# Pool engine in the attention phase: ordering its setup of the key tiles' constant rows against its partial-sum work

A Trainium2 kernel in raw Bass, reviewed for correctness before it was run.

## The reference

~~~python
import numpy as np
import jax
import jax.numpy as jnp
def _softmax(x, axis=-1):
    return jax.nn.softmax(x, axis=axis)
def _gelu(x):
    return jax.nn.gelu(x, approximate=True)
def _silu(x):
    return jax.nn.silu(x)
def _sigmoid(x):
    return jax.nn.sigmoid(x)
def _layernorm(x, axis=-1, eps=1e-05):
    m = jnp.mean(x, axis=axis, keepdims=True)
    v = jnp.var(x, axis=axis, keepdims=True)
    return (x - m) / jnp.sqrt(v + eps)
def _scatter_add(tgt, idx, src, axis=0):
    return tgt.at[idx].add(src)
def _segment_sum(src, seg, n):
    return jax.ops.segment_sum(src, seg, n)
kernel_name = 'mk_cond_seq_d1_seqx_r2_d9c5c8'
def setup_inputs(seed: int=0):
    np.random.seed(seed)
    _w = jnp.asarray
    def _rec_inputs():
        import jax
        import jax.numpy as jnp
        _rk = jax.random.key(seed)
        x = 7.22e-05 + 1 * jax.random.normal(jax.random.fold_in(_rk, 1), (2, 2048, 512), jnp.float32)
        _lenS = 2048 - jax.random.randint(jax.random.fold_in(_rk, 7), (2,), 0, max(1, 2048 // 4) + 1, jnp.int32)
        _lenS2 = 2048 - jax.random.randint(jax.random.fold_in(_rk, 8), (2,), 0, max(1, 2048 // 4) + 1, jnp.int32)
        cond_1024 = 0.00782532 + 1.00527 * jax.random.normal(jax.random.fold_in(_rk, 11), (2, 512), jnp.float32)
        return (x, cond_1024)
    x, cond_1024 = _rec_inputs()
    def _L0_cond_setup():
        import jax, jax.numpy as jnp
        import numpy as np
        H = 512
        NH = 16
        DH = H // NH
        MLP = 4 * H
        EPS = 1e-05
        def _ln(x):
            m = jnp.mean(x, axis=-1, keepdims=True)
            v = jnp.mean((x - m) ** 2, axis=-1, keepdims=True)
            return (x - m) * jax.lax.rsqrt(v + EPS)
        def _modulate(x, shift, scale):
            return x * (1.0 + scale[:, None, :]) + shift[:, None, :]
        key = jax.random.key(seed)
        ks = jax.random.split(key, 12)
        s = 1.0 / np.sqrt(H)
        inp = {'x': jax.random.normal(ks[0], (8, 512, H), jnp.float32), 'c': jax.random.normal(ks[1], (8, H), jnp.float32), 'Wc': jax.random.normal(ks[2], (H, 6 * H), jnp.float32) * s, 'bc': jnp.zeros((6 * H,), jnp.float32), 'Wq': jax.random.normal(ks[3], (H, H), jnp.float32) * s, 'bq': jnp.zeros((H,), jnp.float32), 'Wk': jax.random.normal(ks[4], (H, H), jnp.float32) * s, 'bk': jnp.zeros((H,), jnp.float32), 'Wv': jax.random.normal(ks[5], (H, H), jnp.float32) * s, 'bv': jnp.zeros((H,), jnp.float32), 'Wo': jax.random.normal(ks[6], (H, H), jnp.float32) * s, 'bo': jnp.zeros((H,), jnp.float32), 'W1': jax.random.normal(ks[7], (H, MLP), jnp.float32) * s, 'b1': jnp.zeros((MLP,), jnp.float32), 'W2': jax.random.normal(ks[8], (MLP, H), jnp.float32) * (1.0 / np.sqrt(MLP)), 'b2': jnp.zeros((H,), jnp.float32)}
        return inp
    _L0_cond_all = _L0_cond_setup()
    _L0_cond_in = {k: v for k, v in _L0_cond_all.items() if k in ('Wc', 'bc', 'Wq', 'bq', 'Wk', 'bk', 'Wv', 'bv', 'Wo', 'bo', 'W1', 'b1', 'W2', 'b2')}
    del _L0_cond_all
    return {'x': x, 'cond_1024': cond_1024, 'L0_cond_Wc': _L0_cond_in['Wc'], 'L0_cond_bc': _L0_cond_in['bc'], 'L0_cond_Wq': _L0_cond_in['Wq'], 'L0_cond_bq': _L0_cond_in['bq'], 'L0_cond_Wk': _L0_cond_in['Wk'], 'L0_cond_bk': _L0_cond_in['bk'], 'L0_cond_Wv': _L0_cond_in['Wv'], 'L0_cond_bv': _L0_cond_in['bv'], 'L0_cond_Wo': _L0_cond_in['Wo'], 'L0_cond_bo': _L0_cond_in['bo'], 'L0_cond_W1': _L0_cond_in['W1'], 'L0_cond_b1': _L0_cond_in['b1'], 'L0_cond_W2': _L0_cond_in['W2'], 'L0_cond_b2': _L0_cond_in['b2']}
def reference(x, cond_1024, L0_cond_Wc, L0_cond_bc, L0_cond_Wq, L0_cond_bq, L0_cond_Wk, L0_cond_bk, L0_cond_Wv, L0_cond_bv, L0_cond_Wo, L0_cond_bo, L0_cond_W1, L0_cond_b1, L0_cond_W2, L0_cond_b2):
    import jax
    import jax.numpy as jnp
    def _L0_cond_ref(x, c, Wc, bc, Wq, bq, Wk, bk, Wv, bv, Wo, bo, W1, b1, W2, b2):
        import jax, jax.numpy as jnp
        import numpy as np
        H = 512
        NH = 16
        DH = H // NH
        MLP = 4 * H
        EPS = 1e-05
        def _ln(x):
            m = jnp.mean(x, axis=-1, keepdims=True)
            v = jnp.mean((x - m) ** 2, axis=-1, keepdims=True)
            return (x - m) * jax.lax.rsqrt(v + EPS)
        def _modulate(x, shift, scale):
            return x * (1.0 + scale[:, None, :]) + shift[:, None, :]
        B, S, _ = x.shape
        c6 = jax.nn.silu(c) @ Wc + bc
        sh_msa, sc_msa, g_msa, sh_mlp, sc_mlp, g_mlp = jnp.split(c6, 6, axis=-1)
        xm = _modulate(_ln(x), sh_msa, sc_msa)
        q = (xm @ Wq + bq).reshape(B, S, NH, DH)
        k = (xm @ Wk + bk).reshape(B, S, NH, DH)
        v = (xm @ Wv + bv).reshape(B, S, NH, DH)
        q = q / DH
        w = jnp.einsum('bqhc,bkhc->bhqk', q, k)
        w = jax.nn.softmax(w, axis=-1)
        y = jnp.einsum('bhqk,bkhc->bqhc', w, v).reshape(B, S, H)
        x = x + g_msa[:, None, :] * (y @ Wo + bo)
        xm2 = _modulate(_ln(x), sh_mlp, sc_mlp)
        h = jax.nn.gelu(xm2 @ W1 + b1, approximate=False)
        x = x + g_mlp[:, None, :] * (h @ W2 + b2)
        return x
    x = _L0_cond_ref(x, cond_1024, L0_cond_Wc, L0_cond_bc, L0_cond_Wq, L0_cond_bq, L0_cond_Wk, L0_cond_bk, L0_cond_Wv, L0_cond_bv, L0_cond_Wo, L0_cond_bo, L0_cond_W1, L0_cond_b1, L0_cond_W2, L0_cond_b2)
    return x
_drawn_inputs = setup_inputs
def setup_inputs(seed=0):
    import zlib
    import numpy as np
    out = dict(_drawn_inputs(seed))
    spreads = {'L0_cond_bc': (0.0, 0.1),
     'L0_cond_bq': (0.0, 0.8),
     'L0_cond_bk': (0.0, 0.8),
     'L0_cond_bv': (0.0, 0.1),
     'L0_cond_bo': (0.0, 0.1),
     'L0_cond_b1': (0.0, 0.1),
     'L0_cond_b2': (0.0, 0.1)}
    factors = {'L0_cond_Wq': 4.643, 'L0_cond_Wk': 4.55}
    for name, (base, spread) in spreads.items():
        noise = np.random.default_rng([zlib.crc32(name.encode()), seed]).standard_normal(out[name].shape)
        drawn = base * np.exp(spread * noise) if base else spread * noise
        out[name] = jnp.asarray(drawn.astype(out[name].dtype))
    for name, factor in factors.items():
        out[name] = (out[name] * factor).astype(out[name].dtype)
    return out
~~~

## The kernel before

This version failed with a data race:

~~~text
RaceCondition: Serialization hazard (Pool instruction with Q7 core 0 writing SBUF partitions 96-111 then Pool instruction with Q7 core 6 writing SBUF partitions 96-111): the earlier instruction is Pool instruction #23 and engine Pool is only synchronized with Pool instructions through #20 when the current instruction issues; two Q7 cores both reading, or both writing, the same 16 SBUF partitions at the same time can corrupt data and hang the Pool engine (seen on trn2 hardware). Make the Pool engine wait for the earlier instruction's completion before it issues the current one.
Earlier instruction:
I-3990 :  PL Memset out=[dt.float32@ks3_set+196608:[[2048, 1], [1, 2048]]] mode=Const constant=1065353216  update:S[ones_row]++1
Current instruction:
I-3992 :  PL TensorTensor wait:S[p_done]>=6 out=[dt.float32@low_sum_set:[[4096, 128], [1, 1024]]] in=[dt.float32@probs_set:[[10240, 128], [1, 1024]], dt.float32@probs_set+2048:[[10240, 128], [1, 1024]]] op=AluOpType.add  update:S[low_ready]++1
~~~

Parts that the change does not touch are left out, as marked.

~~~python
import concourse.bass as bass
from concourse import mybir
from contextlib import ExitStack
F32 = mybir.dt.float32
F32R = mybir.dt.float32r
ALU = mybir.AluOpType
ACT = mybir.ActivationFunctionType
AX = mybir.AxisListType
P = 128
B, S, H = 2, 2048, 512
NH = 16
DH = H // NH
MLP = 4 * H
EPS = 1e-5
KT = H // P
HPG = P // DH
G = NH // HPG
TOK = 512
TT = TOK // P
NBLK = B * S // TOK
BPB = S // TOK
NKT = S // P
MT = MLP // P
STACK = 3 * DH
Q_PARTS, K_PARTS = (0, 0, 1), (0, 1, 0)
N_IT = B * G * BPB
N_MAX = BPB * HPG * TT
CHUNK = TOK // P
N_SC = HPG * NKT
N_TILES = N_IT * NKT
N_BLOCKS = N_TILES // 2
N_QUADS = N_TILES // 4
QPI = NKT // 4
LAST_QUAD = N_QUADS - QPI
RING = 5
LEAD, BEFORE = 12, 3
ROW_BC, ROW_BQ, ROW_BK, ROW_BV, ROW_B1, ROW_C = 0, 6 * KT, 7 * KT, 8 * KT, 9 * KT, 9 * KT + MT
ROWS = ROW_C + B * KT
SCALE_MSA, SHIFT_MSA, SCALE_MLP, SHIFT_MLP = 0, KT, 2 * KT, 3 * KT
G_MSA, GBO, G_MLP, GB2 = range(4)
class Space:
    def __init__(self, nc, ctx, name):
        self.parts = ctx.enter_context(nc.sbuf_tensor(f"{name}_parts", [P, KT, TOK], F32R))
        size = KT * TOK * 4
        self.plain = nc.alloc_sbuf_tensor_at(f"{name}_plain", [P, KT, TOK], F32, offset=nc.sbuf_base - size)
class Shared:
    def __init__(self, nc, ctx):
        def sb(name, shape):
            return ctx.enter_context(nc.sbuf_tensor(name, shape, F32))
# ... lines 50 to 56 left out
        self.q_parts = nc.dram_tensor("q_parts", [B * G, P, 2, S], F32, kind="Internal").ap()
        self.k_parts = nc.dram_tensor("k_parts", [B * G, P, 2, S], F32, kind="Internal").ap()
        self.v_rows = nc.dram_tensor("v_rows", [B * S, H], F32, kind="Internal").ap()
        self.inv_rows = nc.dram_tensor("inv_rows", [HPG, TOK], F32, kind="Internal").ap()
        self.y_cols = nc.dram_tensor("y_cols", [B * G, P, S], F32, kind="Internal").ap()
class Late:
    def __init__(self, nc, ctx):
        def sb(name, shape, dt=F32):
            return ctx.enter_context(nc.sbuf_tensor(name, shape, dt))
# ... lines 66 to 76 left out
def project(nc, sh, late, x, c, Wc, bc, Wq, bq, Wk, bk, Wv, bv, b1, bo, b2):
    with ExitStack() as ctx:
        def sb(name, shape, dt=F32):
            return ctx.enter_context(nc.sbuf_tensor(name, shape, dt))
        def pb(name, shape):
            return ctx.enter_context(nc.psum_tensor(name, shape, F32))
        def sem(name):
            return ctx.enter_context(nc.semaphore(name))
# ... lines 85 to 134 left out
        PER_BLOCK = 2 * G + TT
        N_QK = 2 * G
        PARTS = (0, 1, 3, 4, 2, 5)
        RESULTS = (0, 1, 2, 3, 4, 6, 8)
        ROWS_AT = {(1, 0): 2, (1, 4): 3, (2, 0): 4, (3, 0): 5}
        RESULT_AT = {(1, 2): (2, 0), (1, 6): (3, 0), (2, 2): (4, 0), (2, 5): (4, 1), (3, 2): (5, 0), (3, 5): (5, 1)}
        LAST_RESULT = 8
        EARLY = [(0, n) for n in range(N_MAX)] + [(1, 0), (1, 1), "row"] + [(1, n) for n in range(2, LEAD)]
        EARLY_ROW = EARLY.index("row")
# ... lines 144 to 433 left out
                    pe.matmul(bank, hi_l(t), hi_r(t), start=(t == 0), stop=False)
                    pe.matmul(bank, hi_l(t), lo_r(t), start=False, stop=False)
                    last = pe.matmul(bank, lo_l(t), hi_r(t), start=False, stop=(t == KT - 1))
                last.then_inc(mm_done, 1)
            def products(k, q, ms):
                for m in ms:
                    pe.wait_ge(mm_taken, PER_BLOCK * k + m + 1)
                    pe.wait_ge(w_split[m % 2 if m < N_QK else 2], 1)
                    bank = mm_bank[m % 4][:, :]
                    if m < N_QK:
                        n, g = m % 2, m // 2
                        three(bank, lambda t: w_hi[:, n, t, g * P:(g + 1) * P], lambda t: w_lo[:, n, t, g * P:(g + 1) * P],
                              lambda t: xm_hi[:, q, t, :], lambda t: xm_lo[:, q, t, :])
                    else:
                        s = m - N_QK
                        three(bank, lambda t: xm_hi[:, q, t, s * P:(s + 1) * P], lambda t: xm_lo[:, q, t, s * P:(s + 1) * P],
                              lambda t: w_hi[:, 2, t, :], lambda t: w_lo[:, 2, t, :])
            def early(n):
                if n < 2:
                    pe.wait_ge(g_taken, LAST_RESULT)
                else:
                    pe.wait_ge(em_taken, n - 1)
                if n == EARLY_ROW:
                    pe.wait_ge(early_neg, 1)
                    pe.transpose(m_bank[n % 2][0:HPG * TT, 0:P], late.neg_max[:, :], sh.ident[:, :]).then_inc(em_done, 1)
                    return
                i, j = EARLY[n]
                c, h, s = j // (HPG * TT), j // TT % HPG, j % TT
                if j == 0:
                    pe.wait_ge(qm_early[i], 16 * 3)
                if j % (HPG * TT) == 0 and i == 0:
                    pe.wait_ge(km_early[c], 16 * 3)
                pe.matmul(m_bank[n % 2][:, :], qm[i][0:STACK, h, s * P:(s + 1) * P], km[c][0:STACK, h, :],
                          start=True, stop=True).then_inc(em_done, 1)
            def body(k, q, has_next):
                pe.wait_ge(xm_split, 2 + KT * (k + 1))
                for m in range(PER_BLOCK):
                    products(k, q, (m,))
                    if has_next and m == N_QK // 2 - 1:
                        transposes(k + 1, 1 - q)
                    if (k, m) in ROWS_AT:
                        part_rows(ROWS_AT[k, m])
                    if (k, m) in RESULT_AT:
                        e, b = RESULT_AT[k, m]
                        part_columns(e) if e < 4 else part_wide(e, b)
                    for n in early_at.get((k, m), ()):
                        early(n)
            pe.wait_ge(silu_ready, 1)
            part_rows(0)
            pe.wait_ge(select_ready, 1)
            part_columns(0)
            part_rows(1)
            part_columns(1)
            transposes(0, 0)
            for k in range(NBLK):
                body(k, k % 2, k < NBLK - 1)
def due_quad(b):
    return (b - 3) // 2 if b >= 3 and b % 2 == 1 else None
class MaxRing:
    BANKS = 4
    def __init__(self):
        uses = []
        for i in range(N_IT):
            for s in range(N_MAX):
                j, n = (i + 1, s + LEAD) if s + LEAD < N_MAX else (i + 2, s + LEAD - N_MAX)
                if j < N_IT:
                    uses.append(("max", j, n))
                if s == N_MAX - LEAD + BEFORE - 1 and i + 1 < N_IT:
                    uses.append(("row", i + 1))
                b, within = divmod(N_SC * i + s, 2 * HPG)
                if within == 2 * HPG - 1 and due_quad(b) is not None and due_quad(b) <= LAST_QUAD:
                    uses.append(("sum", due_quad(b)))
        self.bank, self.count, self.free_after = {}, {}, {}
        counts = {"vector": 0, "scalar": 0}
        after = []
        for at, use in enumerate(uses):
            reader = "scalar" if use[0] == "sum" else "vector"
            counts[reader] += 1
            self.bank[use], self.count[use] = at % self.BANKS, counts[reader]
            after.append((reader, counts[reader]))
            self.free_after[use] = after[at - self.BANKS] if at >= self.BANKS else None
def attend(nc, sh, late, x, Wo, W1):
    with ExitStack() as ctx:
        def sb(name, shape, dt=F32):
            return ctx.enter_context(nc.sbuf_tensor(name, shape, dt))
        def pb(name, shape):
            return ctx.enter_context(nc.psum_tensor(name, shape, F32))
        def sem(name):
            return ctx.enter_context(nc.semaphore(name))
        km_space, qm_space = maxima_spaces(sh, late)
        km, qm = [t.parts for t in km_space], [t.parts for t in qm_space]
        ks = [late.space[4].parts] + [sb(f"ks{c}", [STACK + 1, HPG, TOK], F32R) for c in range(1, BPB)]
        qs = [late.space[3].parts, sb("qs1", [STACK + 1, HPG, TOK], F32R)]
        vs = sb("vs", [P, NKT, P])
        probs = sb("probs", [P, RING, HPG, TOK])
        low_sum = sb("low_sum", [P, 4, 2, TOK])
        high_sum = sb("high_sum", [P, 2, 2, TOK])
        part_max, neg_max, neg_max_row = late.part_max, late.neg_max, late.neg_max_row
        y_buf = sb("y_buf", [P, TOK])
        d_raw, inv = sb("d_raw", [P, QPI, TOK]), sb("inv", [P, TOK])
        d_small, d_total = sb("d_small", [P, QPI, HPG * TOK // P]), sb("d_total", [P, HPG * TOK // P])
        inv_small = sb("inv_small", [P, HPG * TOK // P])
        s_bank = [pb(f"s_bank{n}", [P, TOK]) for n in range(3)]
        y_bank = pb("y_bank", [P, TOK])
        m_bank = [pb(f"m_bank{n}", [P, TOK]) for n in range(MaxRing.BANKS)]
        ring = MaxRing()
        km_in = [sem(f"km_in{c}") for c in range(BPB)]
        ks_in = [sem(f"ks_in{c}") for c in range(BPB)]
        v_in = [sem(f"v_in{c}") for c in range(BPB)]
        qm_in = [sem(f"qm_in{u}") for u in range(2)]
        qs_in = [sem(f"qs_in{u}") for u in range(2)]
        row_in = [sem(f"row_in{u}") for u in range(2)]
        ones_row = sem("ones_row")
        s_done, p_done, av_done, d_done = sem("s_done"), sem("p_done"), sem("av_done"), sem("d_done")
        low_ready, high_step, last_low_ready = sem("low_ready"), sem("high_step"), sem("last_low_ready")
        y_taken, d_taken, y_normed, inv_ready = sem("y_taken"), sem("d_taken"), sem("y_normed"), sem("inv_ready")
        last_normed = sem("last_normed")
        d_moved, d_summed, small_ready = sem("d_moved"), sem("d_summed"), sem("small_ready")
        inv_stored, inv_in, y_stored = sem("inv_stored"), sem("inv_in"), sem("y_stored")
        m_done, m_taken, neg_ready = sem("m_done"), sem("m_taken"), sem("neg_ready")
        wo_in, next_in = sem("wo_in"), sem("next_in")
        def low_heads(c):
            return slice(0, 2) if c % 2 == 0 else slice(2, 4)
        def high_heads(c):
            return slice(2, 4) if c % 2 == 0 else slice(0, 2)
        def lows(c, n):
            return (low_ready, 2 * c + n) if c < LAST_QUAD else (last_low_ready, 2 * (c - LAST_QUAD) + n)
        def low_slot_free(c, half):
            return c - 1 + half if c % 2 == 0 else c - 1
        block = ctx.enter_context(nc.Block())
        @block.sync
        def _(sp):
            def load_km(group, c):
                load_stacked(sp, km[c], sh.k_parts, K_PARTS, group, c * TOK, km_in[c])
            def load_ks(group, c):
                load_stacked(sp, ks[c], sh.k_parts, K_PARTS, group, c * TOK, ks_in[c])
            def load_v(group, c):
                row, col = group // G * S + c * TOK, group % G * P
                sp.dma_start(vs[:, c * CHUNK:(c + 1) * CHUNK, :],
                             sh.v_rows[row:row + TOK, col:col + P].rearrange("(t p) n -> p t n", p=P)).then_inc(v_in[c], 16)
            def load_qm(i):
                load_stacked(sp, qm[i % 2], sh.q_parts, Q_PARTS, i // BPB, i % BPB * TOK, qm_in[i % 2])
            def load_qs(i):
                load_stacked(sp, qs[i % 2], sh.q_parts, Q_PARTS, i // BPB, i % BPB * TOK, qs_in[i % 2])
            def load_row(i):
                sp.wait_ge(m_taken, ring.count["row", i])
                sp.dma_start(qs[i % 2][STACK:STACK + 1, :, :].rearrange("a h n -> a (h n)").bitcast(F32),
                             neg_max_row[:, :].bitcast(F32)).then_inc(row_in[i % 2], 16)
            def iteration(i):
                group, qt = i // BPB, i % BPB
                more_groups = group + 1 < B * G
                if i + 2 < N_IT:
                    if i:
                        sp.wait_ge(m_done, ring.count["max", i, N_MAX - 1])
                    load_qm(i + 2)
                if i + 1 < N_IT:
                    if i:
                        sp.wait_ge(s_done, N_SC * i)
                    load_qs(i + 1)
                for c in range(BPB - 1 if qt == BPB - 1 else BPB):
                    if qt == BPB - 2 and more_groups:
                        sp.wait_ge(m_done, ring.count["max", i + 1, HPG * TT * (c + 1) - 1])
                        load_km(group + 1, c)
                    if qt == BPB - 1 and more_groups:
                        sp.wait_ge(s_done, N_SC * i + HPG * CHUNK * (c + 1))
                        load_ks(group + 1, c)
                        sp.wait_ge(av_done, NKT * i + CHUNK * (c + 1))
                        load_v(group + 1, c)
                if i + 1 < N_IT:
                    load_row(i + 1)
                if qt == BPB - 1 and more_groups:
                    c = BPB - 1
                    sp.wait_ge(s_done, N_SC * (i + 1))
                    load_ks(group + 1, c)
                    sp.wait_ge(av_done, NKT * (i + 1))
                    load_v(group + 1, c)
            load_v(0, 0)
            for c in range(1, BPB):
                load_ks(0, c)
                load_v(0, c)
            sp.dma_start(late.wo[:, :, :], Wo.rearrange("(t p) n -> p t n", p=P)).then_inc(wo_in, 16)
            for i in range(N_IT - 1):
                iteration(i)
            sp.wait_ge(m_done, ring.count["max", N_IT - 1, N_MAX - 1])
            for c in range(BPB):
                cols = slice(c * MLP // 4, (c + 1) * MLP // 4)
                sp.dma_start(km_space[c].plain[:, :, :], W1[:, cols].rearrange("(t p) n -> p t n", p=P)).then_inc(next_in, 16)
            sp.wait_ge(y_stored, 16 * ((G - 1) * BPB + 1))
            sp.dma_start(qm_space[0].plain[:, :, :], sh.y_cols[0:G, :, 0:TOK].rearrange("g p n -> p g n")).then_inc(next_in, 16)
            sp.dma_start(qm_space[1].plain[:, :, :], x[0, 0:TOK, :].rearrange("(t p) d -> p t d", p=P)).then_inc(next_in, 16)
            sp.wait_ge(next_in, 16 * (BPB + 2))
            sp.wait_ge(wo_in, 16)
            sp.wait_ge(y_stored, 16 * N_IT)
        @block.gpsimd
        def _(pool):
            for s in (*km_in, *qm_in, qs_in[0], ks_in[0]):
                pool.sem_inc(s, 16 * 3)
            pool.sem_inc(row_in[0], 16)
            for c in range(1, BPB):
                pool.memset(ks[c][STACK:STACK + 1, :, :].bitcast(F32), 1.0).then_inc(ones_row, 1)
            def low(c, half):
                first = 4 * c + 2 * half
                hs = low_heads(c)
                if c >= 2:
                    pool.wait_ge(d_done, low_slot_free(c, half))
                pool.wait_ge(p_done, HPG * (first + 1) + hs.stop)
                pool.tensor_tensor(low_sum[:, (2 * c + half) % 4, :, :], probs[:, first % RING, hs, :],
                                   probs[:, (first + 1) % RING, hs, :], ALU.add).then_inc(low_ready, 1)
            def high_first(c):
                hs = high_heads(c)
                if c >= 2:
                    pool.wait_ge(d_done, c - 1)
                pool.wait_ge(p_done, HPG * (4 * c + 1) + hs.stop)
                pool.tensor_tensor(high_sum[:, c % 2, :, :], probs[:, 4 * c % RING, hs, :],
                                   probs[:, (4 * c + 1) % RING, hs, :], ALU.add).then_inc(high_step, 1)
            def high_more(c, r):
                hs = high_heads(c)
                pool.wait_ge(p_done, HPG * (4 * c + r) + hs.stop)
                pool.wait_ge(high_step, 3 * c + r - 1)
                pool.tensor_tensor(high_sum[:, c % 2, :, :], high_sum[:, c % 2, :, :],
                                   probs[:, (4 * c + r) % RING, hs, :], ALU.add).then_inc(high_step, 1)
            def normalise(i):
                pool.wait_ge(y_taken, i + 1)
                pool.wait_ge(inv_in, 16 * (i + 1))
                pool.tensor_tensor(y_buf[:, :], y_buf[:, :], inv[:, :], ALU.mult).then_inc(y_normed, 1)
            for c in range(N_QUADS):
                if c >= QPI and c % QPI == QPI - 1:
                    normalise(c // QPI - 1)
                if c < LAST_QUAD:
                    low(c, 0)
                high_first(c)
                high_more(c, 2)
                high_more(c, 3)
                if c < LAST_QUAD:
                    low(c, 1)
        @block.scalar
        def _(act):
            def take_y(i):
                act.wait_ge(av_done, NKT * (i + 1))
                if i:
                    act.wait_ge(y_stored, 16 * i)
                act.activation(y_buf[:, :], y_bank[:, :], ACT.Copy).then_inc(y_taken, 1)
            def take_sum(c):
                act.wait_ge(d_done, c + 1)
                if c >= QPI and c % QPI == 0:
                    act.wait_ge(d_moved, 16 * c)
                act.activation(d_raw[:, c % QPI, :], m_bank[ring.bank["sum", c]][:, :], ACT.Copy).then_inc(d_taken, 1)
            def take_last_sums():
                act.wait_ge(d_done, N_QUADS)
                act.wait_ge(d_moved, 16 * LAST_QUAD)
                act.activation(d_raw[:, 0, :], m_bank[ring.bank["sum", LAST_QUAD]][:, :], ACT.Copy).then_inc(d_taken, 1)
            def move_sums(i):
                act.wait_ge(d_taken, QPI * (i + 1))
                if i:
                    act.wait_ge(small_ready, i)
                for q in range(QPI):
                    act.dma_start(d_small[:, q, :], d_raw[0:P:DH, q, :]).then_inc(d_moved, 16)
            def store_inv(i):
                act.wait_ge(small_ready, i + 1)
                if i:
                    act.wait_ge(inv_in, 16 * i)
                act.dma_start(sh.inv_rows, inv_small[:, :]).then_inc(inv_stored, 16)
            def load_inv(i):
                act.wait_ge(inv_stored, 16 * (i + 1))
                if i:
                    act.wait_ge(y_normed, i)
                act.dma_start(inv[:, :], sh.inv_rows.rearrange("h (a n) -> h a n", a=1).broadcast_to([HPG, DH, TOK])).then_inc(inv_in, 16)
            def store_y(i):
                group, tok = i // BPB, i % BPB * TOK
                if i < N_IT - 1:
                    act.wait_ge(y_normed, i + 1)
                else:
                    act.wait_ge(last_normed, 1)
                act.dma_start(sh.y_cols[group, :, tok:tok + TOK], y_buf[:, :]).then_inc(y_stored, 16)
            def slot_free(tile):
                c, r = tile // 4, tile % 4
                act.wait_ge(av_done, tile + 1)
                if r != 1:
                    act.wait_ge(*lows(c, 1 + r // 2))
                    act.wait_ge(high_step, 3 * c + max(r, 1))
            for i in range(N_IT):
                for t in range(NKT):
                    tile = NKT * i + t
                    if t == 2 and i:
                        take_y(i - 1)
                    if tile >= 8 and tile % 4 == 0 and (tile - 8) // 4 < LAST_QUAD:
                        take_sum((tile - 8) // 4)
                    for h in range(HPG):
                        act.wait_ge(s_done, HPG * tile + h + 1)
                        if h == 0 and tile >= RING:
                            slot_free(tile - RING)
                        act.activation(probs[:, tile % RING, h, :], s_bank[(HPG * tile + h) % 3][:, :], ACT.Exp).then_inc(p_done, 1)
                    if i:
                        if t == 5:
                            move_sums(i - 1)
                        if t == 8:
                            store_inv(i - 1)
                        if t == 10:
                            load_inv(i - 1)
                        if t == NKT - 1:
                            store_y(i - 1)
            take_y(N_IT - 1)
            take_last_sums()
            store_y(N_IT - 1)
        @block.vector
        def _(v):
            def maximum(i, n):
                c, hs = n // (HPG * TT), n % (HPG * TT)
                v.wait_ge(m_done, ring.count["max", i, n])
                v.tensor_reduce(part_max[:, i % 2, hs, c:c + 1], m_bank[ring.bank["max", i, n]][:, :], AX.X, ALU.max).then_inc(m_taken, 1)
            def negative(i):
                v.wait_ge(m_taken, ring.count["max", i, N_MAX - 1])
                v.tensor_reduce(neg_max[:, :], part_max[:, i % 2, :, :], AX.X, ALU.max, negate=True).then_inc(neg_ready, 1)
            def as_row(i):
                v.wait_ge(m_done, ring.count["row", i])
                if i:
                    v.wait_ge(row_in[(i - 1) % 2], 16 * ((i - 1) // 2 + 1))
                v.tensor_copy(neg_max_row[:, :], m_bank[ring.bank["row", i]][0:HPG * TT, 0:P]).then_inc(m_taken, 1)
            INVERT_AT = 40
            QUARTER = TOK // 4
            def invert_small(i):
                v.wait_ge(d_moved, 16 * QPI * (i + 1))
                v.tensor_reduce(d_total[:, :], d_small[:, :, :].rearrange("p q a -> p a q"), AX.X, ALU.add).then_inc(d_summed, 1)
                v.wait_ge(d_summed, i + 1)
                if i:
                    v.wait_ge(inv_stored, 16 * i)
                v.reciprocal(inv_small[:, :], d_total[:, :]).then_inc(small_ready, 1)
            def invert_last(n):
                v.wait_ge(d_taken, LAST_QUAD + 1)
                s = slice(n * QUARTER, (n + 1) * QUARTER)
                v.reciprocal(inv[:, s], d_raw[:, 0, s]).then_inc(inv_ready, 1)
            def normalise_last():
                v.wait_ge(y_taken, N_IT)
                v.wait_ge(inv_ready, 4)
                v.tensor_tensor(y_buf[:, :], y_buf[:, :], inv[:, :], ALU.mult).then_inc(last_normed, 1)
            def last_low(c, half):
                first = 4 * c + 2 * half
                hs = low_heads(c)
                v.wait_ge(d_done, low_slot_free(c, half))
                v.wait_ge(p_done, HPG * (first + 1) + hs.stop)
                v.tensor_tensor(low_sum[:, (2 * c + half) % 4, :, :], probs[:, first % RING, hs, :],
                                probs[:, (first + 1) % RING, hs, :], ALU.add).then_inc(last_low_ready, 1)
            for i in range(N_IT - 1):
                for n in range(LEAD, N_MAX):
                    maximum(i + 1, n)
                    if i and n == INVERT_AT:
                        invert_small(i - 1)
                negative(i + 1)
                if i + 2 < N_IT:
                    for n in range(BEFORE):
                        maximum(i + 2, n)
                as_row(i + 1)
                if i + 2 < N_IT:
                    for n in range(BEFORE, LEAD):
                        maximum(i + 2, n)
            for q in range(QPI):
                for half in range(2):
                    last_low(LAST_QUAD + q, half)
                if q == 1:
                    invert_small(N_IT - 2)
            for n in range(4):
                invert_last(n)
            normalise_last()
        @block.tensor
        def _(pe):
            def bank_free(use):
                after = ring.free_after[use]
                if after is not None:
                    pe.wait_ge({"vector": m_taken, "scalar": d_taken}[after[0]], after[1])
            def max_product(i, n):
                c, h, s = n // (HPG * TT), n // TT % HPG, n % TT
                if n == 0:
                    pe.wait_ge(qm_in[i % 2], 16 * 3 * (i // 2 + 1))
                if n % (HPG * TT) == 0:
                    pe.wait_ge(km_in[c], 16 * 3 * (i // BPB + 1))
                bank_free(("max", i, n))
                pe.matmul(m_bank[ring.bank["max", i, n]][:, :], qm[i % 2][0:STACK, h, s * P:(s + 1) * P], km[c][0:STACK, h, :],
                          start=True, stop=True).then_inc(m_done, 1)
            def max_transpose(i):
                pe.wait_ge(neg_ready, i + 1)
                bank_free(("row", i))
                pe.transpose(m_bank[ring.bank["row", i]][0:HPG * TT, 0:P], neg_max[:, :], sh.ident[:, :]).then_inc(m_done, 1)
            def scores(i, t, h):
                c, s = t // CHUNK, t % CHUNK
                if h == 0 and s == 0:
                    pe.wait_ge(ks_in[c], 16 * 3 * (i // BPB + 1))
                    if c and i == 0:
                        pe.wait_ge(ones_row, c)
                n = N_SC * i + HPG * t + h
                if n >= 3:
                    pe.wait_ge(p_done, n - 2)
                pe.matmul(s_bank[n % 3][:, :], ks[c][0:STACK + 1, h, s * P:(s + 1) * P], qs[i % 2][0:STACK + 1, h, :], start=True, stop=True).then_inc(s_done, 1)
            def times_v(tile):
                i, t = tile // NKT, tile % NKT
                if t % CHUNK == 0:
                    pe.wait_ge(v_in[t // CHUNK], 16 * (i // BPB + 1))
                if t == 0 and i:
                    pe.wait_ge(y_taken, i)
                pe.wait_ge(p_done, HPG * (tile + 1))
                for h in range(HPG):
                    last = pe.matmul(y_bank[h * DH:(h + 1) * DH, :], vs[:, t, h * DH:(h + 1) * DH], probs[:, tile % RING, h, :],
# ... lines 835 to 885 left out
def feed_forward(nc, sh, late, x, W2, out):
    with ExitStack() as ctx:
        def sb(name, shape, dt=F32):
            return ctx.enter_context(nc.sbuf_tensor(name, shape, dt))
        def pb(name, shape):
            return ctx.enter_context(nc.psum_tensor(name, shape, F32))
        def sem(name):
            return ctx.enter_context(nc.semaphore(name))
# ... lines 894 to 1224 left out
_INS = ["x", "cond_1024"] + ["L0_cond_" + n for n in "Wc bc Wq bq Wk bk Wv bv Wo bo W1 b1 W2 b2".split()]
def kernel(**inputs):
# ... lines 1227 to 1231 left out
    for name in _INS:
        a = np.ascontiguousarray(inputs[name])
        arrays[f"in_{name}"] = a
        args.append(nc.dram_tensor(f"in_{name}", a.shape, mybir.dt.from_np(a.dtype), kind="ExternalInput").ap())
    out = nc.dram_tensor("out", (B, S, H), F32, kind="ExternalOutput").ap()
# ... lines 1237 to 1240 left out
~~~

## The change

The attention phase keeps a row of ones under the stacked keys, so that the score matmul also adds the negated row maximum carried in the query tile. Pool writes that row for three key tiles and then computes partial sums of the probabilities for the softmax denominators. The change makes Pool wait for the completion of its own row writes before the first sum. The sums then cannot overlap those writes on other Q7 cores.

~~~diff
--- before.py
+++ after.py
@@ -630,8 +630,9 @@
                 pool.sem_inc(s, 16 * 3)
             pool.sem_inc(row_in[0], 16)
             for c in range(1, BPB):
                 pool.memset(ks[c][STACK:STACK + 1, :, :].bitcast(F32), 1.0).then_inc(ones_row, 1)
+            pool.wait_ge(ones_row, BPB - 1)
             def low(c, half):
                 first = 4 * c + 2 * half
                 hs = low_heads(c)
                 if c >= 2:
~~~

## The check

The check is the build for the chip, then a run in the instruction-level simulator with its race detector on. The run must end, and the outputs must be finite and agree with the reference within bounds. The ways it can end:

A. it passes
B. a data race: two accesses to the same memory (SBUF, PSUM or DRAM) that nothing orders, a PSUM bank conflict among them
C. a semaphore race: a wait that different increments can meet, or an increment or clear that is not ordered with a wait and can change what the wait sees
D. deadlock or hang: instructions wait on each other for ever, whether the build finds the cycle, the simulator stops, or the run times out
E. NaN or inf turns up in an output or on the way
F. wrong values: finite, but they differ from the reference by more than the check allows
G. a read of memory that was never written or still holds another tile's data, or an access out of bounds
H. the build refuses the kernel: no space, an operand or instruction that the hardware rules do not allow, or a check of the builder such as low-precision accumulation
I. the chip stops the program with an error

## The review, before the run

**The reported hazard.** The earlier access is `pool.memset(ks[c][STACK:STACK + 1, :, :].bitcast(F32), 1.0)`. It covers one partition, 96, and the tool message places it on Q7 core 0. The later access is the 128-partition `low_sum` add, where core 6 writes partitions 96-111. The Trainium skill's "GPSIMD Engine Reference" says consecutive Pool instructions are no barrier between the Q7 cores and asks for a wait on the producer's semaphore. Only the Pool instructions after #20 were unsynchronised, which fits the three memsets being #21-#23.

**Does the wait cover all of them?** `BPB = S // TOK` = 4, so the loop runs c = 1, 2, 3. Each memset does `.then_inc(ones_row, 1)`, attached to the instruction itself, so it fires on completion. `pool.wait_ge(ones_row, BPB - 1)` waits for 3, the total. No visible line increments `ones_row` elsewhere, so the wait needs all three. It stands before the `for c in range(N_QUADS)` loop and therefore before any `tensor_tensor`.

**Memsets against each other.** All three start at partition 96 and use the same core on three different tensors.

**Deadlock.** The memsets wait on nothing in this block, so the new wait always ends. Semaphore waits do not consume, so `pe.wait_ge(ones_row, c)` still sees 1, 2 and 3.

**Other Pool pairs in this phase.** `low`, `high_first`, `high_more` and `normalise` all span partitions 0-127 from partition 0. Each core stays on its own 16 partitions. `high_more` also waits for `high_step` at `3 * c + r - 1`.

**Preset semaphores.** `pool.sem_inc(s, 16 * 3)` can run beside `load_qm(2)`, which has no `m_done` wait at i = 0. The next PE wait on `qm_in[0]` is for i = 2 and needs 96, meaning both the preset 48 and the three DMAs. `km_in` at 48 is waited for by PE before the `m_done` that releases `load_km`.

**`low_sum` and `high_sum`.** Quad c uses slots 0,1 or 2,3 of `low_sum` by parity; slot 1 is last read by the sum of quad c-1, the others by that of quad c-2. `d_done >= c - 1` covers that, and the even second half asks for one more. That sum falls due at block 2c+1, whose tiles Pool needs anyway. `high_sum` has two slots and the same wait.

**`probs`, five slots.** `slot_free` waits for `av_done`, the low pair and `high_step >= 3c + max(r, 1)`. Skipping r = 1 is safe, because r = 0 already waited for the same pair and step.

**`d_raw` and the last iteration.** `take_sum` covers quads 0-123 and `take_last_sums` brings `d_taken` to 125 = `LAST_QUAD + 1`. `d_moved` reaches 31·4·16 = 1984 = 16·124, which is what `take_last_sums` waits for.

**`y_buf` and `inv`.** Pool waits for `y_taken` and `inv_in`; the store waits for `y_normed`; the next copy waits for `y_stored`. Vector's final write of `inv` follows `d_taken` = 125. That follows `y_stored` of iteration 30 on the Scalar queue, and so Pool's last read.

**Constant row.** The key loads carry three stacked parts of `DH` rows, so they should touch rows 0-95 and leave the ones in row 96 for every group. The body of `load_stacked` is not shown.

**Numerics, shapes, space.** No value, shape, dtype or allocation changes.

**Least trusted place.** The earlier run stopped at Pool's first add in this phase, so it proves nothing about the rest of `attend` or `feed_forward`. The bodies of `feed_forward` and part of the PE schedule are not shown. A Pool instruction there that starts at a non-zero partition, beside a full-width one with nothing ordering the two, could raise the same hazard. The visible phase has no second such pair, and the project phase got through with its own Pool work.

Chances: A 0.75, B 0.13, C 0.03, D 0.03, E 0.01, F 0.02, G 0.01, H 0.01, I 0.01.

Forecast: A

## The result

The version deadlocked.

~~~text
DeadlockException: Deadlock detected!
simulate(): machine quiescent with 7 timeline(s) still parked — deadlock:
  core 0 I-12264: parked on SemWait { wait: SyncWait { sync_type: semaphore, id: 194, ant_name: Some("m_done"), wait_mode: sem_ge_imm, wait_value: Some(56), wait_reg: None }, receive_overhead_ns: 11 }
  core 0 I-16740: parked on SemWait { wait: SyncWait { sync_type: semaphore, id: 196, ant_name: Some("neg_ready"), wait_mode: sem_ge_imm, wait_value: Some(2), wait_reg: None }, receive_overhead_ns: 12 }
  core 0 I-3389: parked on SemWait { wait: SyncWait { sync_type: semaphore, id: 195, ant_name: Some("m_taken"), wait_mode: sem_ge_imm, wait_value: Some(56), wait_reg: None }, receive_overhead_ns: 0 }
  core 0 I-4033: parked on SemWait { wait: SyncWait { sync_type: semaphore, id: 177, ant_name: Some("p_done"), wait_mode: sem_ge_imm, wait_value: Some(56), wait_reg: None }, receive_overhead_ns: 35 }
  core 0 I-4035: parked on DeviceAcquire { device: Engine { engine: Pool, component: WAIT_STAGE }, role: OTHER, parts: DeviceParts { mask: 65535, mode: 0 } }
  core 0 I-6115: parked on SemWait { wait: SyncWait { sync_type: semaphore, id: 176, ant_name: Some("s_done"), wait_mode: sem_ge_imm, wait_value: Some(56), wait_reg: None }, receive_overhead_ns: 8 }
  core 0 I-6117: parked on DeviceAcquire { device: Engine { engine: Activation, component: WAIT_STAGE }, role: OTHER, parts: DeviceParts { mask: 65535, mode: 0 } }
  Core 0: DVE waits for PE, PE waits for DVE.
  Core 0: DVE is stuck at I-12264 (EventSemaphore, just before kernel.py:752): m_done (Sem194) is 55 and must be >= 56. PE I-16741 (Matmult, kernel.py:816) would add 1, but comes 1 instruction after I-16740, where PE is stuck; 1947 more instructions would add to it.
  Core 0: PE is stuck at I-16740 (EventSemaphore, just before kernel.py:816): neg_ready (Sem196) is 1 and must be >= 2. DVE I-12393 (TensorReduce, kernel.py:747) would add 1, but comes 65 instructions after I-12264, where DVE is stuck; 29 more instructions would add to it.
  Core 0: SP is stuck at I-3389 (DMACopy, kernel.py:580): m_taken (Sem195) is 55 and must be >= 56. DVE I-12265 (TensorCopy, kernel.py:752) would add 1, but comes 1 instruction after I-12264, where DVE is stuck; 1947 more instructions would add to it.
  Core 0: ACT is stuck at I-6115 (Activation, kernel.py:726): s_done (Sem176) is 55 and must be >= 56. PE I-16743 (Matmult, kernel.py:826) would add 1, but comes 2 instructions after I-16740, where PE is stuck; 1992 more instructions would add to it.
[cut]
~~~

## The repair

A later version passed the same check. Against the failing version:

~~~diff
--- before.py
+++ after.py
@@ -805,19 +805,19 @@
                 c, h, s = n // (HPG * TT), n // TT % HPG, n % TT
                 if n == 0:
                     pe.wait_ge(qm_in[i % 2], 16 * 3 * (i // 2 + 1))
                 if n % (HPG * TT) == 0:
                     pe.wait_ge(km_in[c], 16 * 3 * (i // BPB + 1))
                 bank_free(("max", i, n))
                 pe.matmul(m_bank[ring.bank["max", i, n]][:, :], qm[i % 2][0:STACK, h, s * P:(s + 1) * P], km[c][0:STACK, h, :],
                           start=True, stop=True).then_inc(m_done, 1)
             def max_transpose(i):
-                pe.wait_ge(neg_ready, i + 1)
+                pe.wait_ge(neg_ready, i)
                 bank_free(("row", i))
                 pe.transpose(m_bank[ring.bank["row", i]][0:HPG * TT, 0:P], neg_max[:, :], sh.ident[:, :]).then_inc(m_done, 1)
             def scores(i, t, h):
                 c, s = t // CHUNK, t % CHUNK
                 if h == 0 and s == 0:
                     pe.wait_ge(ks_in[c], 16 * 3 * (i // BPB + 1))
                     if c and i == 0:
                         pe.wait_ge(ones_row, c)
                 n = N_SC * i + HPG * t + h
~~~

## Why

**The fault.** `max_transpose` on PE has `pe.wait_ge(neg_ready, i + 1)`. The only visible increment of `neg_ready` is the reduce in `negative`. Vector calls that as `negative(i + 1)` inside `for i in range(N_IT - 1):`, so for iterations 1 to 31 only (`N_IT` = 2·4·4 = 32). After `negative(k)` the semaphore therefore stands at k. The wait asks for one more, as if a `negative(0)` had also run here. Iteration 0's row is transposed in `project`, behind a different semaphore, `early_neg`, and the Pool presets do not touch `neg_ready`.

**The cycle, in code order.**
- On Vector, the first trip runs `negative(1)`, which makes `neg_ready` 1. Then come three maxima of iteration 2, then `as_row(1)`. Its first wait is `v.wait_ge(m_done, ring.count["row", i])`. `negative(2)` stands later, in the next trip.
- On PE, `max_transpose(1)` first waits for `neg_ready` >= 2. Only behind that wait comes the transpose that increments `m_done`.

So PE waits for `negative(2)`, which lies behind `as_row(1)`. Vector, at `as_row(1)`, waits for the transpose, which lies behind PE's wait.

**The arithmetic agrees with the message.**
- `MaxRing` places 52 maxima of iteration 1 and 3 of iteration 2 ahead of row 1. Its count is therefore 56, and `m_done` stands at 55.
- From the stuck Vector wait to `negative(2)` there are one copy, 9 + 52 maxima, two instructions of `invert_small(0)` and the reduce itself. That makes 65 instructions, as printed.
- One increment made, the one named and "29 more instructions" give 31 in total. A wait by row 31 for 32 could never be met, even without the cycle.

**The other engines follow.** SP is at `load_row(1)`, which needs `m_taken` >= 56. ACT needs the 56th score, which PE has not issued. Pool needs `p_done` >= 56, which is `low(3, 0)`: `first` = 12, and 4·13 + 4 = 56.

**The change under review is not the cause.** `pool.wait_ge(ones_row, BPB - 1)` was met, because Pool got as far as quad 3. No race is reported in the printed text. The `neg_ready` wait is the same text in the version before. That run stopped at a Pool add following the memsets, which left the deadlock hidden. What it would have done further on is not run.

**The repair.** Its one line, `pe.wait_ge(neg_ready, i)`, makes the threshold equal to the number of increments that exist once `negative(i)` has completed. It is a cure: the transpose still waits for exactly the reduce that wrote its input. `neg_max` cannot be overwritten early either, because Vector reaches `negative(i + 1)` only after `as_row(i)` has seen that transpose done. The passing run confirms it, with the `ones_row` wait left in place.

**Not settled.** The PE loop that calls `max_transpose` is among the lines left out, and the message is cut. The message and `MaxRing` fix the order only as far as used above.

## On a chip

The fault would do harm on a chip: PE and Vector would wait on each other for ever and the execute would time out. This rests on the code's counts and on the Trainium skill's "Debugging Trainium Hangs", which names unsatisfiable semaphore waits as a cause of kernel hangs; no chip run is shown.

## The review in hindsight

The review was right about the change itself: three increments, a wait for three, and Pool free to go on. Its deadlock check stayed with the new wait: "The memsets wait on nothing in this block, so the new wait always ends." That is true, but it closes only the new wait. Elsewhere in `attend` the review counted some semaphores, such as `d_taken` and `d_moved`, but it never counted `neg_ready`.

It saw that the earlier run "proves nothing about the rest of `attend`". It then named only a repeat of the Pool hazard and put deadlock at 0.03.

The visible lines were enough. `negative(i + 1)` over `range(N_IT - 1)` gives 31 increments, starting with iteration 1. `MaxRing` lists rows 1 to 31, and `max_transpose` waits for `i + 1`, so 2 to 32. Row 1 needs 2 while `as_row(1)` precedes `negative(2)` on Vector.

## What to carry to other kernels

When a run stopped early on one fault, treat all code past that point as never run, and count every semaphore there, not only the one the fix touches. Where the first trip's work is moved to an earlier phase, list which trips really increment each semaphore and compare the last wait with the total. A wait that is one too high becomes a cycle as soon as the next increment lies behind something that needs the waiter.
